# A change to a kernel

A Trainium2 kernel in raw Bass. Each change is traced through the code before it is run; then its result is given, and at the end why.

## The inputs

From the reference program:

~~~python
kernel_name = 'mk_decoder_postln_d1_seqx_r8_ea30e3'
~~~

The reference program's inputs, by name, type and shape:

~~~text
x: float32 [2, 256, 256]
ctx_2048: float32 [2, 512, 256]
mask_BxS2_ik0: int32 [2, 512]
L0_attn_W_in: float32 [256, 768]
L0_attn_b_in: float32 [768]
L0_attn_W_out: float32 [256, 256]
L0_attn_b_out: float32 [256]
L0_attn_gamma: float32 [256]
L0_attn_beta: float32 [256]
L0_xattn_Wq: float32 [256, 256]
L0_xattn_bq: float32 [256]
L0_xattn_Wk: float32 [256, 256]
L0_xattn_bk: float32 [256]
L0_xattn_Wv: float32 [256, 256]
L0_xattn_bv: float32 [256]
L0_xattn_Wo: float32 [256, 256]
L0_xattn_bo: float32 [256]
L0_xattn_ln_gamma: float32 [256]
L0_xattn_ln_beta: float32 [256]
L0_xattn_residual_scale: float32 []
L0_ffn_gate_w: float32 [704, 256]
L0_ffn_up_w: float32 [704, 256]
L0_ffn_down_w: float32 [256, 704]
L0_ffn_gate_s: float32 [704]
L0_ffn_up_s: float32 [704]
L0_ffn_down_s: float32 [256]
~~~

## The kernel

This version passes the check below. Parts that the changes do not touch are left out, as marked.

~~~python
from contextlib import ExitStack
import numpy as np
import concourse.bass as bass
from concourse import mybir
ALU = mybir.AluOpType
ACT = mybir.ActivationFunctionType
F32 = mybir.dt.float32
BF16 = mybir.dt.bfloat16
I32 = mybir.dt.int32
P = 128
B = 2
S = 256
T = 512
D = 256
ROT = D // 2
DC = D // P
TT = S // P
KT = T // P
NH = 16
HD = D // NH
HG = 4
NG = NH // HG
FC = 6
EPS = 1e-5
SCORE_SCALE = 1.0 / np.sqrt(HD)
# ... lines 26 to 29 left out
Q_PARTS = (0, 1, 2, 0, 1, 2, 0, 1)
K_PARTS = (0, 0, 0, 1, 1, 1, 2, 2)
C_GAMMA, C_BETA, C_BIN, C_BQ, C_BK, C_GS, C_US, C_RS = 0, 2, 4, 6, 8, 10, 16, 22
NCOL = 23
R_BKV, R_BOUT, R_BV, R_BO, R_LG, R_LB, R_DS = 0, 512, 768, 1024, 1280, 1536, 1792
NROW = 2048
class Plan:
    def __init__(self, jobs):
        self.at = {}
        self.before = {}
        count = [0] * 8
        last = {}
        for name, banks in jobs:
# ... lines 43 to 45 left out
            for k in banks:
                if k in last and last[k] not in self.before[name]:
                    self.before[name].append(last[k])
# ... lines 49 to 63 stand in the diff
        jobs += [(("scores", b, s), [2 * (s % 2), 2 * (s % 2) + 1]) for s in range(2)]
        for s in range(steps):
            if s + 2 < steps:
                jobs.append((("scores", b, s + 2), [2 * (s % 2), 2 * (s % 2) + 1]))
            if s % KT == 0:
                jobs.append((("pv", b, s // KT), [4 + s // KT % 2]))
            g = s // KT - 1
            if g >= 0 and s % KT == 1:
                jobs.append((("pvt", b, g), [6 + g % 2]))
            if g >= 0 and s % KT == 3 and g % 2 == 1:
# ... lines 74 to 92 left out
def decoder_layer(nc, x, ctx_t, mask_cols, cols, rows, rope_cos, rope_sin, w_in, w_out,
                  wq_t, wk_t, wv_t, wo_t, gate_t, up_t, down_t, out):
    with ExitStack() as stack:
        def sb(name, shape, dt=F32):
            return stack.enter_context(nc.sbuf_tensor(name, shape, dt))
        def sem(name):
            return stack.enter_context(nc.semaphore(name))
        def per_batch(name):
            return [sem(f"{name}{b}") for b in range(B)]
        w_in_sb = sb("w_in_sb", [P, DC, 3 * D])
        w_out_sb = sb("w_out_sb", [P, DC, D])
        wq_sb = sb("wq_sb", [P, DC, D])
        wk_sb = sb("wk_sb", [P, DC, D])
        wv_sb = sb("wv_sb", [P, DC, D])
        wo_sb = sb("wo_sb", [P, DC, D])
        gate_sb = sb("gate_sb", [P, DC, FC * P])
        up_sb = sb("up_sb", [P, DC, FC * P])
        down_sb = sb("down_sb", [P, FC, D])
        col = sb("col", [P, NCOL])
        row = sb("row", [P, NROW])
        cos = sb("cos", [P, TT, ROT])
        sin = sb("sin", [P, TT, ROT])
        mask_sb = sb("mask_sb", [P, B * KT], I32)
        mask_bias = sb("mask_bias", [P, B * KT])
# ... lines 117 to 119 left out
        x_sb = sb("x_sb", [P, B * TT, D])
        x2b = sb("x2b", [P, B * TT, D])
# ... lines 122 to 126 left out
        z = sb("z", [P, B * TT, D])
        z_t = sb("z_t", [P, DC, B * S])
        kv = sb("kv", [P, TT, 2, D])
        turned = sb("turned", [P, TT, 2, ROT])
        crossed = sb("crossed", [P, TT, 2, ROT])
        kv_prod = sb("kv_prod", [P, B, TT, D])
        squares = sb("squares", [P, TT, 2, D], BF16)
        norm_sq = sb("norm_sq", [P, B, TT, 2])
        norm_inv = sb("norm_inv", [P, B, TT, 2])
# ... lines 136 to 142 stand in the diff
        ctx_sb = sb("ctx_sb", [P, DC, B * T])
        k_f = sb("k_f", [P, DC, T])
        k_rest = sb("k_rest", [P, DC, T])
        k_part = [sb(f"k_part{i}", [P, DC, T], BF16) for i in range(3)]
        q_f = sb("q_f", [P, DC, S])
        q_rest = sb("q_rest", [P, DC, S])
        q_part = [sb(f"q_part{i}", [P, DC, S], BF16) for i in range(3)]
        k_stack = sb("k_stack", [P, NH, B * T], BF16)
        q_stack = sb("q_stack", [P, NH, B * S], BF16)
        v_sb = sb("v_sb", [P, B * KT, NH, 32])
        weights = sb("weights", [P, NE, HG, S])
        pv_sb = sb("pv_sb", [P, 2, S])
        total_inv = sb("total_inv", [P, TT, HG])
        ctx_out_t = sb("ctx_out_t", [P, DC, S])
        ctx_out = crossed[:].rearrange("p t a r -> p t (a r)")
        delta = turned[:].rearrange("p t a r -> p t (a r)")
        x2 = x2b[:]
        x2_t = z_t[:]
        silu = k_f[:].rearrange("p c (a s) -> p c a s", a=2)
# ... lines 162 to 171 stand in the diff
        const_ready = sem("const_ready")
        ident_ready = sem("ident_ready")
# ... lines 174 to 180 stand in the diff
        pool_step = sem("pool_step")
        z_ready = per_batch("z_ready")
        crossed_ready = per_batch("crossed_ready")
        prod_ready = per_batch("prod_ready")
# ... lines 185 to 191 stand in the diff
        k_stacked, q_stacked = per_batch("k_stacked"), per_batch("q_stacked")
        clipped = sem("clipped")
        weights_used = sem("weights_used")
        final_ready = sem("final_ready")
        stored = sem("stored")
# ... lines 197 to 199 left out
        def taken(*job):
            banks, n = PLAN.at[job]
            return bank_taken[banks[0]], n
        def bank(*job):
            return PLAN.at[job][0][0]
        def full(*job):
            return bank_filled[bank(*job)], 1
        def take(*job):
            return bank_taken[bank(*job)], 1
        STEPS = NG * KT
        def used(n):
            if n % KT == KT - 1:
                return filled("pv", *divmod(n // KT, NG))
            return weights_used, n - n // KT + 1
        def exp_of(b, s):
            return b * STEPS + s + 1
        block = stack.enter_context(nc.Block())
        @block.sync
# ... lines 218 to 259 stand in the diff
            sp.wait_ge(stored, 16 * B * TT)
        @block.gpsimd
        def _(pool):
            steps = [0]
            def link(ins):
                steps[0] += 1
                ins.then_inc(pool_step, 1)
                pool.wait_ge(pool_step, steps[0])
            nc.gpsimd.memset(power[:], -0.5).then_inc(const_ready, 1)
# ... lines 269 to 276 stand in the diff
                uses[0] += 1
                pool.wait_ge(var_ready, uses[0])
# ... lines 279 to 301 stand in the diff
                pool.wait_ge(*taken("kv", b, 0))
                pool.wait_ge(*taken("kv", b, 1))
                if b > 0:
                    pool.wait_ge(prod_ready[b - 1], 2)
                for odd in range(2):
                    for t in range(TT):
                        last = nc.gpsimd.tensor_tensor(
                            crossed[:, t, :, odd::2], kv[:, t, :, 1 - odd:ROT:2],
                            sin[:, t, odd::2].unsqueeze(1).to_broadcast([P, 2, ROT // 2]), ALU.mult)
                last.then_inc(crossed_ready[b], 1)
            def norms(b):
# ... lines 313 to 335 stand in the diff
                pool.wait_ge(var_ready, uses[0])
                link(nc.gpsimd.tensor_tensor(rstd[:, b, :], var_eps[:, b, :], power[:, 0:TT], ALU.pow))
                nc.gpsimd.tensor_tensor(rstd_rs[:, b, :], rstd[:, b, :],
                                        res2[:, 0:1].to_broadcast([P, TT]), ALU.mult).then_inc(rstd_ready, 1)
# ... lines 340 to 344 left out
            for t in range(TT):
                uses[0] += 1
                pool.wait_ge(var_ready, uses[0])
                nc.gpsimd.tensor_tensor(rstd[:, 1, t:t + 1], var_eps[:, 1, t:t + 1], power[:, 0:1], ALU.pow).then_inc(rstd_ready, 1)
        @block.scalar
        def _(act):
            act.dma_start(col[:], cols).then_inc(loaded["col"], 16)
            act.dma_start(mask_sb[:], mask_cols).then_inc(loaded["mask"], 16)
            def k_bias(b, c):
                act.wait_ge(*filled("k", b, c))
                if b > 0:
                    act.wait_ge(krest_ready[b - 1], 1)
                nc.scalar.activation(k_f[:, c, :], ps[:, bank("k", b, c), :], ACT.Identity,
# ... lines 358 to 372 stand in the diff
                    last = nc.scalar.activation(z_t[:, c, S * b:S * (b + 1)], ps[:, bank("zt", b), S * c:S * (c + 1)],
                                                ACT.Identity, scale=col[:, C_GAMMA + c:C_GAMMA + c + 1],
                                                bias=col[:, C_BETA + c:C_BETA + c + 1])
                last.then_inc(*take("zt", b))
            def square_norms(b):
                if b > 0:
                    act.wait_ge(norms_ready[b - 1], 2 * TT)
                for t in range(TT):
                    act.wait_ge(*taken("kv", b, t))
# ... lines 382 to 397 stand in the diff
                                     ps[:, bank(job, b), :].rearrange("p (c s) -> p c s", c=DC), ACT.Copy).then_inc(*take(job, b))
            def q_bias(b):
                act.wait_ge(*filled("q", b))
                if b > 0:
                    act.wait_ge(qpart_ready[b - 1], 3)
                for c in range(DC):
# ... lines 404 to 414 stand in the diff
                    kt = s % KT
                    e = exp_of(b, s)
                    act.wait_ge(*filled("scores", b, s))
                    if e > NE:
                        act.wait_ge(*used(e - NE - 1))
                    k0 = bank("scores", b, s)
                    nc.scalar.activation(weights[:, (e - 1) % NE], ps[:, k0:k0 + 2, :].rearrange("p a (h s) -> p (a h) s", h=2),
                                         ACT.Exp, scale=SCORE_SCALE,
# ... lines 423 to 428 stand in the diff
                pair[0] += 1
                if pair[0] > 2:
                    before = pair[0] - 3
                    act.wait_ge(*taken("up", before // (FC // 2), before % (FC // 2)))
                for i in range(2):
                    last = nc.scalar.activation(silu[:, (pair[0] - 1) % 2, i, :], ps[:, bank("gate", b, m), S * i:S * (i + 1)], ACT.Silu,
                                         scale=col[:, C_GS + 2 * m + i:C_GS + 2 * m + i + 1])
                last.then_inc(*take("gate", b, m))
# ... lines 437 to 442 left out
        def _(dve):
            steps = [0]
            def link(ins):
# ... lines 446 to 452 stand in the diff
                tiles = list(tiles)
                for t in tiles:
                    last = nc.vector.bn_stats(stats[:, b, t, :], src(t))
                link(last)
                for t in tiles:
                    last = nc.vector.bn_aggr(mean_var[:, b, t, :], stats[:, b, t, :])
                link(last)
                a, z_ = tiles[0], tiles[-1] + 1
# ... lines 461 to 473 stand in the diff
            nc.vector.tensor_scalar(mask_bias[:], mask_sb[:], 0.5, MASKED, ALU.is_le, ALU.mult).then_inc(mask_ready, 1)
            dve.wait_ge(loaded["col"], 16)
# ... lines 476 to 481 stand in the diff
                    if b > 0 and t == 0:
                        dve.wait_ge(norms_ready[b - 1], 2 * TT)
                    nc.vector.tensor_tensor(kv[:, t].rearrange("p a d -> p (a d)"), ps[:, bank("kv", b, t), :],
                                            row[:, R_BKV:R_BKV + 2 * D], ALU.add).then_inc(*take("kv", b, t))
                dve.wait_ge(*taken("kv", b, 0))
                dve.wait_ge(*taken("kv", b, 1))
                for t in range(TT):
                    nc.vector.tensor_tensor(turned[:, t], kv[:, t, :, 0:ROT],
                                            cos[:, t].unsqueeze(1).to_broadcast([P, 2, ROT]), ALU.mult)
                nc.vector.tensor_tensor(kv_prod[:, b, :, ROT:], kv[:, :, 0, ROT:], kv[:, :, 1, ROT:], ALU.mult).then_inc(prod_ready[b], 1)
                dve.wait_ge(prod_ready[b], 1)
                dve.wait_ge(crossed_ready[b], 1)
                link(nc.vector.tensor_tensor(turned[:], turned[:], crossed[:], ALU.add))
                nc.vector.tensor_tensor(kv_prod[:, b, :, 0:ROT], turned[:, :, 0, :], turned[:, :, 1, :], ALU.mult).then_inc(prod_ready[b], 1)
            def gate_queries(b):
                dve.wait_ge(*filled("a", b))
                nc.vector.tensor_scalar(gate_a[:, b, :], ps[:, bank("a", b), 0:DC], 0.5, 0.5,
                                        ALU.mult, ALU.add).then_inc(*take("a", b))
                dve.wait_ge(*taken("a", b))
                dve.wait_ge(*filled("aq", b))
                for c in range(DC):
                    last = nc.vector.tensor_scalar(aq_t[:, c, S * b:S * (b + 1)], ps[:, bank("aq", b), S * c:S * (c + 1)],
                                            col[:, C_BIN + c:C_BIN + c + 1], gate_a[:, b, c:c + 1],
                                            ALU.add, ALU.mult)
                last.then_inc(*take("aq", b))
            def v_bias(b, n):
                dve.wait_ge(*filled("v", b, n))
                dve.wait_ge(v_ones, b + 1)
                for i in range(2):
                    kt = b * KT + 2 * n + i
                    last = nc.vector.tensor_tensor(v_sb[:, kt, :, 0:HD],
# ... lines 513 to 554 stand in the diff
                if n >= 2:
                    dve.wait_ge(*filled("pvt", *divmod(n - 2, NG)))
                nc.vector.tensor_copy(pv_sb[:, n % 2, :], ps[:, bank("pv", b, g), 0:S]).then_inc(*take("pv", b, g))
            def normalise_ctx(b, g):
                dve.wait_ge(*filled("pvt", b, g))
                t_view = ps[:, bank("pvt", b, g), 0:TT * P].rearrange("p (t h r) -> p t h r", t=TT, r=32)
                link(nc.vector.reciprocal(total_inv[:], t_view[:, :, :, HD]))
                for t in range(TT):
                    last = nc.vector.tensor_tensor(
                        ctx_out[:, t, g * HG * HD:(g + 1) * HG * HD].rearrange("p (h d) -> p h d", d=HD),
                        t_view[:, t, :, 0:HD], total_inv[:, t].unsqueeze(2).to_broadcast([P, HG, HD]), ALU.mult)
                last.then_inc(*take("pvt", b, g))
            def take_ctx(b, c):
# ... lines 568 to 570 left out
                nc.vector.tensor_copy(ctx_out_t[:, c, :], ps[:, bank("ctxt", b, c), 0:S]).then_inc(*take("ctxt", b, c))
            def stream2_norm(b):
                dve.wait_ge(*filled("delta", b))
                nc.vector.tensor_tensor(delta, ps[:, bank("delta", b), :].rearrange("p (t d) -> p t d", t=TT),
                                        row_of(R_BO), ALU.add).then_inc(*take("delta", b))
# ... lines 576 to 582 stand in the diff
                link(last)
                link(nc.vector.tensor_tensor(delta, delta, row_of(R_LG), ALU.mult))
                dve.wait_ge(x1b_ready[b], 1)
                link(nc.vector.tensor_tensor(delta, delta, x1b[:, TT * b:TT * (b + 1)], ALU.add))
                moments(b, lambda t: delta[:, t, :])
            def stream2(b):
                normalise(b, lambda t: delta[:, t, :], lambda t: x2[:, TT * b + t, :], x2_ready[b])
            dve.wait_ge(res_ready, 2)
            for b in range(B):
                for s in range(STEPS):
                    e = exp_of(b, s)
# ... lines 594 to 599 stand in the diff
                            take_pv(b, g)
                        elif b > 0:
                            take_pv(b - 1, NG - 1)
                    if g >= 0 and s % KT == 2:
# ... lines 604 to 614 left out
                    if s % KT == 0 and g == 2:
# ... lines 616 to 619 left out
            def gated(b, m):
                dve.wait_ge(*filled("up", b, m))
                pair[0] += 1
                dve.wait_ge(*taken("gate", b, m))
                if b > 0:
                    dve.wait_ge(*filled("down", b - 1, TT - 1))
                for i in range(2):
                    last = nc.vector.scalar_tensor_tensor(out=hidden[:, 2 * m + i, :], in0=ps[:, bank("up", b, m), S * i:S * (i + 1)],
# ... lines 628 to 630 left out
                last.then_inc(*take("up", b, m))
            def output(b, tiles):
                tiles = list(tiles)
                dve.wait_ge(*((x2_ready[B - 1], TT) if b == 0 else (final_ready, TT * b)))
                for t in tiles:
                    dve.wait_ge(*filled("down", b, t))
                    nc.vector.tensor_tensor(delta[:, t, :], ps[:, bank("down", b, t), 0:D], row[:, R_DS:R_DS + D],
                                            ALU.mult).then_inc(*take("down", b, t))
                dve.wait_ge(*taken("down", b, tiles[-1]))
# ... lines 640 to 657 left out
        def _(pe):
            done = []
            def begin(*job):
                assert ORDER[len(done)] == job, (ORDER[len(done)], job)
                done.append(job)
                for earlier in PLAN.before[job]:
                    pe.wait_ge(*taken(*earlier))
            def transposes(job, src, ready, need):
                begin(*job)
                pe.wait_ge(ready, need)
                for c in range(DC):
                    for t in range(TT):
                        last = nc.tensor.transpose(ps[:, bank(*job), S * c + P * t:S * c + P * (t + 1)],
                                                   src[:, TT * job[1] + t, P * c:P * (c + 1)], ident[:])
                last.then_inc(*full(*job))
# ... lines 673 to 678 left out
            def kv_proj(b, t):
                begin("kv", b, t)
                n = TT * b + t
                for i in range(DC):
                    last = nc.tensor.matmul(ps[:, bank("kv", b, t), :], z_t[:, i, P * n:P * (n + 1)],
                                            w_in_sb[:, i, D:3 * D], start=(i == 0), stop=(i == DC - 1))
                last.then_inc(*full("kv", b, t))
            def feature_proj(job, w, src):
                b = job[1]
                begin(*job)
                for c in range(DC):
                    for i in range(DC):
                        last = nc.tensor.matmul(ps[:, bank(*job), S * c:S * (c + 1)], w[:, i, P * c:P * (c + 1)],
                                                src[:, i, S * b:S * (b + 1)], start=(i == 0), stop=(i == DC - 1))
                last.then_inc(*full(*job))
            def token_proj(job, w, src, offset):
                begin(*job)
                for t in range(TT):
                    for i in range(DC):
                        last = nc.tensor.matmul(ps[:, bank(*job), D * t:D * (t + 1)],
                                                src[:, i, offset + P * t:offset + P * (t + 1)], w[:, i, :],
                                                start=(i == 0), stop=(i == DC - 1))
                last.then_inc(*full(*job))
            def similarity(b):
                begin("a", b)
                pe.wait_ge(prod_ready[b], 2)
                pe.wait_ge(pair_ready[b], 1)
                for c in range(DC):
                    for t in range(TT):
                        last = nc.tensor.matmul(ps[:, bank("a", b), c:c + 1], kv_prod[:, b, t, P * c:P * (c + 1)],
                                                pair_inv[:, b, t:t + 1], start=(t == 0), stop=(t == TT - 1))
                last.then_inc(*full("a", b))
            def y_proj(b):
                pe.wait_ge(*taken("aq", b))
                token_proj(("y", b), w_out_sb, aq_t, S * b)
# ... lines 714 to 750 stand in the diff
                k0 = bank("scores", b, s)
                for j in range(HG):
                    h = g * HG + j
                    last = nc.tensor.matmul(ps[:, k0 + j // 2, S * (j % 2):S * (j % 2 + 1)],
                                            k_stack[:, h, T * b + P * kt:T * b + P * (kt + 1)],
                                            q_stack[:, h, S * b:S * (b + 1)], start=True, stop=True)
                last.then_inc(*full("scores", b, s))
            def weigh(b, s):
                g, kt = divmod(s, KT)
# ... lines 760 to 763 left out
                for j in range(HG):
                    last = nc.tensor.matmul(ps[32 * j:32 * (j + 1), bank("pv", b, g), 0:S],
                                            v_sb[:, b * KT + kt, g * HG + j, :], weights[:, (e - 1) % NE, j, :],
                                            start=(kt == 0), stop=(kt == KT - 1))
                last.then_inc(*(full("pv", b, g) if kt == KT - 1 else (weights_used, 1)))
            def transpose_pv(b, g):
                n = b * NG + g
                begin("pvt", b, g)
                pe.wait_ge(*taken("pv", b, g))
                for t in range(TT):
                    last = nc.tensor.transpose(ps[:, bank("pvt", b, g), P * t:P * (t + 1)],
                                               pv_sb[:, n % 2, P * t:P * (t + 1)], ident[:])
                last.then_inc(*full("pvt", b, g))
            def transpose_ctx(b, c):
                begin("ctxt", b, c)
                pe.wait_ge(*taken("pvt", b, 2 * c))
                pe.wait_ge(*taken("pvt", b, 2 * c + 1))
                for t in range(TT):
                    last = nc.tensor.transpose(ps[:, bank("ctxt", b, c), P * t:P * (t + 1)],
                                               ctx_out[:, t, P * c:P * (c + 1)], ident[:])
                last.then_inc(*full("ctxt", b, c))
            def out_proj(b):
                pe.wait_ge(*taken("ctxt", b, 0))
                pe.wait_ge(*taken("ctxt", b, 1))
                token_proj(("delta", b), wo_sb, ctx_out_t, 0)
            pe.wait_ge(loaded["wo"], 16)
            for b in range(B):
                pe.wait_ge(k_stacked[b], 16 * len(K_PARTS))
                pe.wait_ge(q_stacked[b], 16 * len(Q_PARTS))
                pe.wait_ge(*taken("v", b, 0))
                pe.wait_ge(*taken("v", b, 1))
                scores(b, 0)
                scores(b, 1)
                for s in range(STEPS):
# ... lines 798 to 800 left out
                    g = s // KT - 1
                    if g >= 0 and s % KT == 1:
                        transpose_pv(b, g)
                    if g >= 0 and s % KT == 3 and g % 2 == 1:
# ... lines 805 to 814 left out
            def inner(kind, w, b, m):
                begin(kind, b, m)
                for i in range(2):
                    f = 2 * m + i
                    for c in range(DC):
                        last = nc.tensor.matmul(ps[:, bank(kind, b, m), S * i:S * (i + 1)], w[:, c, P * f:P * (f + 1)],
                                                x2_t[:, c, S * b:S * (b + 1)], start=(c == 0), stop=(c == DC - 1))
                last.then_inc(*full(kind, b, m))
            def down(b, t):
                begin("down", b, t)
                for f in range(FC):
                    pe.wait_ge(*taken("up", b, f // 2))
# ... lines 827 to 829 left out
            pe.wait_ge(loaded["gate"], 16)
            pe.wait_ge(loaded["up"], 16)
            pe.wait_ge(*taken("x2t", 0))
# ... lines 833 to 840 left out
            pe.wait_ge(loaded["down"], 16)
# ... lines 842 to 844 left out
            pe.wait_ge(*taken("x2t", 1))
# ... lines 846 to 850 left out
def kernel(x, ctx_2048, mask_BxS2_ik0, L0_attn_W_in, L0_attn_b_in, L0_attn_W_out, L0_attn_b_out,
# ... lines 852 to 867 left out
    rows = np.concatenate([np.asarray(a) for a in (
# ... lines 869 to 899 left out
~~~

## The check

Each version is built for the chip and then run in the instruction-level simulator with its race detector on. The run must end, and the outputs must be finite and agree with the reference within bounds. A version can fail by a data race, a semaphore race, a deadlock, NaN or inf, wrong values, a read of memory that it has not written, or a refusal by the build. The simulator fills memory that was never written with NaN and refuses most reads of bytes that still belong to an earlier tile.

## Change 1, to the kernel above

~~~diff
--- before.py
+++ after.py
@@ -49,15 +49,13 @@
                 last[k] = name
 def plan():
     jobs = [
-        (("k", 0, 0), [0]), (("k", 0, 1), [1]),
-        (("zt", 0), [2]), (("zt", 1), [3]),
-        (("kv", 0, 0), [4]), (("kv", 0, 1), [5]), (("aq", 0), [6]),
-        (("kv", 1, 0), [7]), (("kv", 1, 1), [0]), (("aq", 1), [1]),
-        (("k", 1, 0), [2]), (("a", 0), [3]), (("k", 1, 1), [4]), (("y", 0), [5]),
-        (("v", 0, 0), [7]), (("v", 0, 1), [0]),
-        (("a", 1), [3]), (("y", 1), [2]),
-        (("x1t", 0), [6]), (("v", 1, 0), [4]), (("q", 0), [5]), (("v", 1, 1), [7]),
-        (("x1t", 1), [3]), (("q", 1), [1]),
+        (("zt", 0), [0]), (("kv", 0, 0), [1]), (("kv", 0, 1), [2]), (("zt", 1), [3]), (("aq", 0), [4]),
+        (("kv", 1, 0), [5]), (("kv", 1, 1), [6]), (("aq", 1), [7]),
+        (("k", 0, 0), [0]), (("a", 0), [3]), (("k", 0, 1), [1]), (("y", 0), [2]),
+        (("a", 1), [3]), (("v", 0, 0), [5]), (("y", 1), [6]),
+        (("x1t", 0), [0]), (("v", 0, 1), [1]), (("q", 0), [2]),
+        (("x1t", 1), [3]), (("k", 1, 0), [4]), (("q", 1), [5]), (("k", 1, 1), [7]),
+        (("v", 1, 0), [6]), (("v", 1, 1), [4]),
     ]
     for b in range(B):
         steps = NG * KT
@@ -136,7 +134,6 @@
         pair_inv = sb("pair_inv", [P, B, TT])
         gate_a = sb("gate_a", [P, B, DC])
         aq_t = sb("aq_t", [P, DC, B * S])
-        h1 = sb("h1", [P, TT, D])
         x1 = sb("x1", [P, B * TT, D])
         x1b = sb("x1b", [P, B * TT, D])
         x1_t = sb("x1_t", [P, DC, B * S])
@@ -162,10 +159,10 @@
         hidden = ctx_sb[:].rearrange("p c (f s) -> p (c f) s", s=S)[:, 0:FC]
         final = z[:]
         ps = stack.enter_context(nc.psum_tensor("ps", [P, 8, 512], F32))
-        q_scratch = nc.dram_tensor("q_scratch", (B, 3, D, S), BF16, kind="Internal").ap()
-        k_scratch = nc.dram_tensor("k_scratch", (B, 3, D, T), BF16, kind="Internal").ap()
+        q_scratch = nc.dram_tensor("q_scratch", (B, 3, HD, NH, S), BF16, kind="Internal").ap()
+        k_scratch = nc.dram_tensor("k_scratch", (B, 3, HD, NH, T), BF16, kind="Internal").ap()
         loaded = {n: sem(f"loaded_{n}") for n in
-                  ("x", "col", "row", "cos", "sin", "mask", "ctx0", "ctx1", "wk", "wv", "w_in", "w_out",
+                  ("x0", "x1", "col", "row", "late_row", "cos", "sin", "mask", "ctx0", "ctx1", "wk", "wv", "w_in", "w_out",
                    "wq", "wo", "gate", "up", "down")}
         bank_filled = [sem(f"bank_filled{k}") for k in range(8)]
         bank_taken = [sem(f"bank_taken{k}") for k in range(8)]
@@ -174,7 +171,6 @@
         mask_ready = sem("mask_ready")
         res_ready = sem("res_ready")
         v_ones = sem("v_ones")
-        x2b_ready = sem("x2b_ready")
         var_ready = sem("var_ready")
         rstd_ready = sem("rstd_ready")
         dve_step = sem("dve_step")
@@ -185,7 +181,7 @@
         norms_ready, pair_ready = per_batch("norms_ready"), per_batch("pair_ready")
         x1_ready, x1b_ready, x2_ready = per_batch("x1_ready"), per_batch("x1b_ready"), per_batch("x2_ready")
         kpart_ready, krest_ready = per_batch("kpart_ready"), per_batch("krest_ready")
-        k3_ready = per_batch("k3_ready")
+        k2_ready, k3_ready = per_batch("k2_ready"), per_batch("k3_ready")
         qpart_ready = per_batch("qpart_ready")
         k_stored = [[sem(f"k_stored{b}{i}") for i in range(3)] for b in range(B)]
         q_stored = [[sem(f"q_stored{b}{i}") for i in range(3)] for b in range(B)]
@@ -218,42 +214,51 @@
         def _(sp):
             def by_chunk(a):
                 return a.rearrange("(c p) n -> p c n", p=P)
-            sp.dma_start(x_sb[:], x.rearrange("(t p) d -> p t d", p=P)).then_inc(loaded["x"], 16)
-            sp.dma_start(wk_sb[:], by_chunk(wk_t)).then_inc(loaded["wk"], 16)
-            sp.dma_start(ctx_sb[:, :, 0:T], by_chunk(ctx_t)[:, :, 0:T]).then_inc(loaded["ctx0"], 16)
+            def batch(b, n):
+                return slice(n * b, n * (b + 1))
+            x_v = x.rearrange("(t p) d -> p t d", p=P)
+            sp.dma_start(x_sb[:, batch(0, TT)], x_v[:, batch(0, TT)]).then_inc(loaded["x0"], 16)
             sp.dma_start(w_in_sb[:], by_chunk(w_in)).then_inc(loaded["w_in"], 16)
-            sp.dma_start(row[:], rows.to_broadcast([P, NROW])).then_inc(loaded["row"], 16)
+            sp.dma_start(x_sb[:, batch(1, TT)], x_v[:, batch(1, TT)]).then_inc(loaded["x1"], 16)
+            sp.dma_start(row[:, 0:R_BV], rows[:, 0:R_BV].to_broadcast([P, R_BV])).then_inc(loaded["row"], 16)
             sp.dma_start(cos[:], rope_cos.rearrange("(t p) d -> p t d", p=P)).then_inc(loaded["cos"], 16)
             sp.dma_start(sin[:], rope_sin.rearrange("(t p) d -> p t d", p=P)).then_inc(loaded["sin"], 16)
-            sp.dma_start(ctx_sb[:, :, T:], by_chunk(ctx_t)[:, :, T:]).then_inc(loaded["ctx1"], 16)
+            sp.dma_start(wk_sb[:], by_chunk(wk_t)).then_inc(loaded["wk"], 16)
+            sp.dma_start(ctx_sb[:, :, batch(0, T)], by_chunk(ctx_t)[:, :, batch(0, T)]).then_inc(loaded["ctx0"], 16)
             sp.dma_start(w_out_sb[:], by_chunk(w_out)).then_inc(loaded["w_out"], 16)
             sp.dma_start(wv_sb[:], by_chunk(wv_t)).then_inc(loaded["wv"], 16)
+            sp.dma_start(row[:, R_BV:], rows[:, R_BV:].to_broadcast([P, NROW - R_BV])).then_inc(loaded["late_row"], 16)
             sp.dma_start(wq_sb[:], by_chunk(wq_t)).then_inc(loaded["wq"], 16)
-            def store_parts(scratch, part, ready, stored_, b):
-                for i in range(3):
-                    sp.wait_ge(*ready[i])
-                    sp.dma_start(scratch[b, i].rearrange("(c p) t -> p c t", p=P), part[i][:]).then_inc(stored_[b][i], 16)
-            def stack_up(scratch, parts, stack_sb, width, stored_, stacked, b):
-                for n, i in enumerate(parts):
-                    sp.wait_ge(stored_[b][i], 16)
-                    sp.dma_start(stack_sb[HD * n:HD * (n + 1), :, b * width:(b + 1) * width],
-                                 scratch[b, i].rearrange("(h d) t -> d h t", d=HD)).then_inc(stacked[b], 16)
-            def move_k(b):
-                store_parts(k_scratch, k_part, [(kpart_ready[b], 2), (kpart_ready[b], 4), (k3_ready[b], 1)],
-                            k_stored, b)
-                stack_up(k_scratch, K_PARTS, k_stack, T, k_stored, k_stacked, b)
-            def move_q(b):
-                store_parts(q_scratch, q_part, [(qpart_ready[b], 1), (qpart_ready[b], 2), (qpart_ready[b], 3)],
-                            q_stored, b)
-                stack_up(q_scratch, Q_PARTS, q_stack, S, q_stored, q_stacked, b)
-            move_k(0)
+            sp.dma_start(ctx_sb[:, :, batch(1, T)], by_chunk(ctx_t)[:, :, batch(1, T)]).then_inc(loaded["ctx1"], 16)
             sp.dma_start(wo_sb[:], by_chunk(wo_t)).then_inc(loaded["wo"], 16)
-            move_k(1)
-            move_q(0)
-            move_q(1)
             sp.dma_start(gate_sb[:], by_chunk(gate_t)).then_inc(loaded["gate"], 16)
             sp.dma_start(up_sb[:], by_chunk(up_t)).then_inc(loaded["up"], 16)
             sp.dma_start(down_sb[:], by_chunk(down_t)).then_inc(loaded["down"], 16)
+            def store_part(scratch, part, i, stored_, b):
+                for c in range(DC):
+                    sp.dma_start(scratch[b, i, :, NH // DC * c:NH // DC * (c + 1)].rearrange("d h t -> h d t"),
+                                 part[i][:, c]).then_inc(stored_[b][i], 16)
+            def move_k(b):
+                for i, ready in enumerate([(kpart_ready[b], 2), (k2_ready[b], 1), (k3_ready[b], 1)]):
+                    sp.wait_ge(*ready)
+                    store_part(k_scratch, k_part, i, k_stored, b)
+                for n, i in enumerate(K_PARTS):
+                    sp.wait_ge(k_stored[b][i], 16 * DC)
+                    sp.dma_start(k_stack[HD * n:HD * (n + 1), :, batch(b, T)], k_scratch[b, i]).then_inc(k_stacked[b], 16)
+            def move_q(b):
+                for i in range(3):
+                    sp.wait_ge(qpart_ready[b], i + 1)
+                    store_part(q_scratch, q_part, i, q_stored, b)
+                for i in range(3):
+                    sp.wait_ge(q_stored[b][i], 16 * DC)
+                for n in range(0, len(Q_PARTS), 3):
+                    parts = Q_PARTS[n:n + 3]
+                    sp.dma_start(q_stack[HD * n:HD * (n + len(parts)), :, batch(b, S)],
+                                 q_scratch[b, 0:len(parts)].rearrange("i d h t -> (i d) h t")).then_inc(q_stacked[b], 16)
+            move_k(0)
+            move_q(0)
+            move_q(1)
+            move_k(1)
             for n in range(B * TT):
                 sp.wait_ge(final_ready, n + 1)
                 sp.dma_start(out[n * P:(n + 1) * P, :], final[:, n, :]).then_inc(stored, 16)
@@ -269,8 +274,6 @@
             link(nc.gpsimd.memset(ident[:], 0.0))
             nc.gpsimd.affine_select(out=ident[:], in_=ident[:], compare_op=ALU.not_equal, fill=1.0, base=0,
                                     pattern=[[-1, P]], channel_multiplier=1).then_inc(ident_ready, 1)
-            nc.gpsimd.memset(v_sb[:, 0:KT], 1.0).then_inc(v_ones, 1)
-            nc.gpsimd.memset(v_sb[:, KT:2 * KT], 1.0).then_inc(v_ones, 1)
             pool.wait_ge(const_ready, 1)
             uses = [0]
             def inverse_root(b):
@@ -279,23 +282,17 @@
                 nc.gpsimd.tensor_tensor(rstd[:, b, :], var_eps[:, b, :], power[:, 0:TT], ALU.pow).then_inc(rstd_ready, 1)
             inverse_root(0)
             inverse_root(1)
-            pool.wait_ge(loaded["x"], 16)
-            link(nc.gpsimd.tensor_tensor(x2b[:], x_sb[:], x_sb[:], ALU.add))
-            pool.wait_ge(loaded["row"], 16)
-            def add_b_out(b):
-                nc.gpsimd.tensor_tensor(x2b[:, TT * b:TT * (b + 1)], x2b[:, TT * b:TT * (b + 1)],
-                                        row[:, R_BOUT:R_BOUT + D].unsqueeze(1).to_broadcast([P, TT, D]),
-                                        ALU.add).then_inc(x2b_ready, 1)
+            nc.gpsimd.memset(v_sb[:, 0:KT], 1.0).then_inc(v_ones, 1)
             def k_remainder(b, n):
-                pool.wait_ge(kpart_ready[b], 2 * n + 2)
                 if n == 0:
+                    pool.wait_ge(kpart_ready[b], 2)
                     pool.wait_ge(*taken("k", b, 0))
                     pool.wait_ge(*taken("k", b, 1))
                     nc.gpsimd.tensor_tensor(k_rest[:], k_f[:], k_part[0][:], ALU.subtract).then_inc(krest_ready[b], 1)
                 else:
-                    pool.wait_ge(krest_ready[b], 1)
+                    pool.wait_ge(k2_ready[b], 1)
                     if b > 0:
-                        pool.wait_ge(k_stored[b - 1][2], 16)
+                        pool.wait_ge(k_stored[b - 1][2], 16 * DC)
                     nc.gpsimd.tensor_tensor(k_part[2][:], k_rest[:], k_part[1][:], ALU.subtract).then_inc(k3_ready[b], 1)
             def cross_terms(b):
                 pool.wait_ge(loaded["sin"], 16)
@@ -313,23 +310,23 @@
                 pool.wait_ge(norms_ready[b], 2 * TT)
                 link(nc.gpsimd.tensor_tensor(norm_inv[:, b], norm_sq[:, b], power[:, 0:4].rearrange("p (a c) -> p a c", a=2), ALU.pow))
                 nc.gpsimd.tensor_tensor(pair_inv[:, b], norm_inv[:, b, :, 0], norm_inv[:, b, :, 1], ALU.mult).then_inc(pair_ready[b], 1)
-            k_remainder(0, 0)
-            add_b_out(0)
-            k_remainder(0, 1)
             cross_terms(0)
             norms(0)
-            add_b_out(1)
             cross_terms(1)
             norms(1)
-            k_remainder(1, 0)
+            nc.gpsimd.memset(v_sb[:, KT:2 * KT], 1.0).then_inc(v_ones, 1)
+            k_remainder(0, 0)
             inverse_root(0)
-            k_remainder(1, 1)
+            k_remainder(0, 1)
             inverse_root(1)
+            pool.wait_ge(loaded["late_row"], 16)
             for b in range(B):
                 pool.wait_ge(x1_ready[b], 2)
                 nc.gpsimd.tensor_tensor(x1b[:, TT * b:TT * (b + 1)], x1[:, TT * b:TT * (b + 1)],
                                         row[:, R_LB:R_LB + D].unsqueeze(1).to_broadcast([P, TT, D]),
                                         ALU.add).then_inc(x1b_ready[b], 1)
+            k_remainder(1, 0)
+            k_remainder(1, 1)
             pool.wait_ge(res_ready, 2)
             def after_cross(b):
                 uses[0] += 1
@@ -358,15 +355,8 @@
                                      bias=col[:, C_BK + c:C_BK + c + 1]).then_inc(*take("k", b, c))
                 act.wait_ge(*taken("k", b, c))
                 if b > 0:
-                    act.wait_ge(k_stored[b - 1][0], 16)
+                    act.wait_ge(k_stored[b - 1][0], 16 * DC)
                 nc.scalar.activation(k_part[0][:, c, :], k_f[:, c, :], ACT.Copy).then_inc(kpart_ready[b], 1)
-            def k_second(b):
-                act.wait_ge(krest_ready[b], 1)
-                if b > 0:
-                    act.wait_ge(k_stored[b - 1][1], 16)
-                    act.wait_ge(k3_ready[b - 1], 1)
-                for c in range(DC):
-                    nc.scalar.activation(k_part[1][:, c, :], k_rest[:, c, :], ACT.Copy).then_inc(kpart_ready[b], 1)
             def z_scale(b):
                 act.wait_ge(*filled("zt", b))
                 for c in range(DC):
@@ -382,16 +372,6 @@
                     for n in range(2):
                         nc.scalar.activation(squares[:, t, n, :], kv[:, t, n, :], ACT.Square,
                                              accum_out=norm_sq[:, b, t, n:n + 1]).then_inc(norms_ready[b], 1)
-            act.wait_ge(loaded["col"], 16)
-            k_bias(0, 0)
-            k_bias(0, 1)
-            z_scale(0)
-            z_scale(1)
-            k_second(0)
-            square_norms(0)
-            square_norms(1)
-            k_bias(1, 0)
-            k_bias(1, 1)
             def copy_t(job, b, dst):
                 act.wait_ge(*filled(job, b))
                 nc.scalar.activation(dst[:, :, S * b:S * (b + 1)],
@@ -404,11 +384,20 @@
                     last = nc.scalar.activation(q_f[:, c, :], ps[:, bank("q", b), S * c:S * (c + 1)], ACT.Identity,
                                          bias=col[:, C_BQ + c:C_BQ + c + 1])
                 last.then_inc(*take("q", b))
-            k_second(1)
+            nc.scalar.preload_act_table(ACT.Exp)
+            act.wait_ge(loaded["col"], 16)
+            z_scale(0)
+            z_scale(1)
+            square_norms(0)
+            square_norms(1)
+            k_bias(0, 0)
+            k_bias(0, 1)
             copy_t("x1t", 0, x1_t)
             q_bias(0)
             copy_t("x1t", 1, x1_t)
+            k_bias(1, 0)
             q_bias(1)
+            k_bias(1, 1)
             act.wait_ge(mask_ready, 1)
             for b in range(B):
                 for s in range(STEPS):
@@ -423,6 +412,7 @@
                                          bias=mask_bias[:, b * KT + kt:b * KT + kt + 1]).then_inc(*take("scores", b, s))
                     if b == 1 and s == 15:
                         copy_t("x2t", 0, x2_t)
+            nc.scalar.preload_act_table(ACT.Silu)
             pair = [0]
             def silus(b, m):
                 act.wait_ge(*filled("gate", b, m))
@@ -446,7 +436,7 @@
                 steps[0] += 1
                 ins.then_inc(dve_step, 1)
                 dve.wait_ge(dve_step, steps[0])
-            roots = [0]
+            roots, root_of = [0], [0] * B
             def row_of(start, width=D):
                 return row[:, start:start + width].unsqueeze(1).to_broadcast([P, TT, width])
             def moments(b, src, scale=None, eps=EPS, tiles=range(TT)):
@@ -461,13 +451,14 @@
                 nc.vector.tensor_scalar(var_eps[:, b, a:z_], mean_var[:, b, a:z_, 1], 1.0 if scale is None else scale,
                                         eps, ALU.mult, ALU.add).then_inc(var_ready, 1)
                 roots[0] += 1
+                root_of[b] = roots[0]
             def normalise(b, src, dst, ready, factor=rstd, tiles=range(TT)):
-                dve.wait_ge(rstd_ready, roots[0])
+                dve.wait_ge(rstd_ready, root_of[b])
                 for t in tiles:
                     nc.vector.tensor_scalar(dst(t), src(t), mean_var[:, b, t, 0:1], factor[:, b, t:t + 1],
                                             ALU.subtract, ALU.mult).then_inc(ready, 1)
-            dve.wait_ge(loaded["x"], 16)
             for b in range(B):
+                dve.wait_ge(loaded[f"x{b}"], 16)
                 moments(b, lambda t: x_sb[:, TT * b + t, :])
                 normalise(b, lambda t: x_sb[:, TT * b + t, :], lambda t: z[:, TT * b + t, :], z_ready[b])
             dve.wait_ge(loaded["mask"], 16)
@@ -476,6 +467,11 @@
             nc.vector.tensor_scalar(res2[:, 0:1], col[:, C_RS:C_RS + 1], 0.0, 0.3, ALU.max, ALU.min).then_inc(res_ready, 1)
             dve.wait_ge(res_ready, 1)
             nc.vector.tensor_tensor(res2[:, 1:2], res2[:, 0:1], res2[:, 0:1], ALU.mult).then_inc(res_ready, 1)
+            dve.wait_ge(loaded["row"], 16)
+            for t in range(B * TT):
+                last = nc.vector.scalar_tensor_tensor(out=x2b[:, t], in0=x_sb[:, t], scalar=2.0,
+                                                      in1=row[:, R_BOUT:R_BOUT + D], op0=ALU.mult, op1=ALU.add)
+            link(last)
             def first_attention(b):
                 for t in range(TT):
                     dve.wait_ge(*filled("kv", b, t))
@@ -513,42 +509,52 @@
                                             ps[:, bank("v", b, n), D * i:D * (i + 1)].rearrange("p (h d) -> p h d", d=HD),
                                             row[:, R_BV:R_BV + D].rearrange("p (h d) -> p h d", d=HD), ALU.add)
                 last.then_inc(*take("v", b, n))
-            def stream1(b):
+            def stream1_sum(b):
+                h1 = x2b[:, TT * b:TT * (b + 1)]
                 dve.wait_ge(*filled("y", b))
-                dve.wait_ge(x2b_ready, b + 1)
-                nc.vector.tensor_tensor(h1[:], ps[:, bank("y", b), :].rearrange("p (t d) -> p t d", t=TT),
-                                        x2b[:, TT * b:TT * (b + 1)], ALU.add).then_inc(*take("y", b))
+                nc.vector.tensor_tensor(h1, ps[:, bank("y", b), :].rearrange("p (t d) -> p t d", t=TT), h1,
+                                        ALU.add).then_inc(*take("y", b))
                 dve.wait_ge(*taken("y", b))
-                moments(b, lambda t: h1[:, t, :])
-                normalise(b, lambda t: h1[:, t, :], lambda t: x1[:, TT * b + t, :], x1_ready[b])
+                moments(b, lambda t: x2b[:, TT * b + t, :])
+            def stream1_norm(b):
+                normalise(b, lambda t: x2b[:, TT * b + t, :], lambda t: x1[:, TT * b + t, :], x1_ready[b])
+            def k_second(b):
+                dve.wait_ge(krest_ready[b], 1)
+                if b > 0:
+                    dve.wait_ge(k_stored[b - 1][1], 16 * DC)
+                    dve.wait_ge(k3_ready[b - 1], 1)
+                nc.vector.tensor_copy(k_part[1][:], k_rest[:]).then_inc(k2_ready[b], 1)
             def split_q(b):
                 dve.wait_ge(*taken("q", b))
                 if b > 0:
-                    dve.wait_ge(q_stored[b - 1][0], 16)
+                    dve.wait_ge(q_stored[b - 1][0], 16 * DC)
                 nc.vector.tensor_copy(q_part[0][:], q_f[:]).then_inc(qpart_ready[b], 1)
                 dve.wait_ge(qpart_ready[b], 1)
                 link(nc.vector.tensor_tensor(q_rest[:], q_f[:], q_part[0][:], ALU.subtract))
                 if b > 0:
-                    dve.wait_ge(q_stored[b - 1][1], 16)
+                    dve.wait_ge(q_stored[b - 1][1], 16 * DC)
                 nc.vector.tensor_copy(q_part[1][:], q_rest[:]).then_inc(qpart_ready[b], 1)
                 dve.wait_ge(qpart_ready[b], 2)
                 if b > 0:
-                    dve.wait_ge(q_stored[b - 1][2], 16)
+                    dve.wait_ge(q_stored[b - 1][2], 16 * DC)
                 nc.vector.tensor_tensor(q_part[2][:], q_rest[:], q_part[1][:], ALU.subtract).then_inc(qpart_ready[b], 1)
-            dve.wait_ge(loaded["row"], 16)
             dve.wait_ge(loaded["cos"], 16)
             first_attention(0)
             first_attention(1)
             gate_queries(0)
-            stream1(0)
+            stream1_sum(0)
+            gate_queries(1)
+            stream1_norm(0)
+            k_second(0)
+            dve.wait_ge(loaded["late_row"], 16)
             v_bias(0, 0)
+            stream1_sum(1)
             v_bias(0, 1)
-            gate_queries(1)
-            stream1(1)
+            stream1_norm(1)
+            split_q(0)
+            split_q(1)
             v_bias(1, 0)
-            split_q(0)
             v_bias(1, 1)
-            split_q(1)
             def take_pv(b, g):
                 n = b * NG + g
                 dve.wait_ge(*filled("pv", b, g))
@@ -576,7 +582,7 @@
                 dve.wait_ge(*taken("delta", b))
                 moments(b, lambda t: delta[:, t, :], scale=res2[:, 1:2])
             def stream2_sum(b):
-                dve.wait_ge(rstd_ready, roots[0])
+                dve.wait_ge(rstd_ready, root_of[b])
                 for t in range(TT):
                     last = nc.vector.tensor_scalar(delta[:, t, :], delta[:, t, :], mean_var[:, b, t, 0:1], rstd_rs[:, b, t:t + 1],
                                                    ALU.subtract, ALU.mult)
@@ -594,6 +600,8 @@
                     dve.wait_ge(*taken("scores", b, s))
                     w = weights[:, (e - 1) % NE].rearrange("p h s -> p (h s)")
                     nc.vector.tensor_scalar(w, w, E_HIGH, E_LOW, ALU.min, ALU.max).then_inc(clipped, 1)
+                    if b == 0 and s == 2:
+                        k_second(1)
                     g = s // KT - 1
                     if s % KT == 0:
                         if g >= 0:
@@ -714,37 +722,40 @@
             def q_proj(b):
                 pe.wait_ge(*taken("x1t", b))
                 feature_proj(("q", b), wq_sb, x1_t)
+            pe.wait_ge(ident_ready, 1)
+            transposes(("zt", 0), z, z_ready[0], 2)
+            pe.wait_ge(loaded["w_in"], 16)
+            pe.wait_ge(*taken("zt", 0))
+            kv_proj(0, 0)
+            kv_proj(0, 1)
+            transposes(("zt", 1), z, z_ready[1], 2)
+            feature_proj(("aq", 0), w_in_sb, z_t)
+            pe.wait_ge(*taken("zt", 1))
+            kv_proj(1, 0)
+            kv_proj(1, 1)
+            feature_proj(("aq", 1), w_in_sb, z_t)
             pe.wait_ge(loaded["wk"], 16)
             pe.wait_ge(loaded["ctx0"], 16)
             k_proj(0, 0)
+            similarity(0)
             k_proj(0, 1)
-            pe.wait_ge(ident_ready, 1)
-            transposes(("zt", 0), z, z_ready[0], 2)
-            transposes(("zt", 1), z, z_ready[1], 2)
-            pe.wait_ge(loaded["w_in"], 16)
-            for b in range(B):
-                pe.wait_ge(*taken("zt", b))
-                kv_proj(b, 0)
-                kv_proj(b, 1)
-                feature_proj(("aq", b), w_in_sb, z_t)
+            pe.wait_ge(loaded["w_out"], 16)
+            y_proj(0)
+            similarity(1)
+            pe.wait_ge(loaded["wv"], 16)
+            token_proj(("v", 0, 0), wv_sb, ctx_sb, 0)
+            y_proj(1)
+            transposes(("x1t", 0), x1, x1_ready[0], 2)
+            token_proj(("v", 0, 1), wv_sb, ctx_sb, S)
+            pe.wait_ge(loaded["wq"], 16)
+            q_proj(0)
+            transposes(("x1t", 1), x1, x1_ready[1], 2)
             pe.wait_ge(loaded["ctx1"], 16)
             k_proj(1, 0)
-            similarity(0)
+            q_proj(1)
             k_proj(1, 1)
-            pe.wait_ge(loaded["w_out"], 16)
-            y_proj(0)
-            pe.wait_ge(loaded["wv"], 16)
-            token_proj(("v", 0, 0), wv_sb, ctx_sb, 0)
-            token_proj(("v", 0, 1), wv_sb, ctx_sb, S)
-            similarity(1)
-            y_proj(1)
-            transposes(("x1t", 0), x1, x1_ready[0], 2)
             token_proj(("v", 1, 0), wv_sb, ctx_sb, T)
-            pe.wait_ge(loaded["wq"], 16)
-            q_proj(0)
             token_proj(("v", 1, 1), wv_sb, ctx_sb, T + S)
-            transposes(("x1t", 1), x1, x1_ready[1], 2)
-            q_proj(1)
             def scores(b, s):
                 g, kt = divmod(s, KT)
                 begin("scores", b, s)
~~~

### Trace

1. Hunks in the diff's order.
 - Plan: the first 24 PSUM jobs get a new order and new banks.
 - `h1` is dropped.
 - `q_scratch`/`k_scratch` become (B, 3, HD, NH, width). `loaded` gains x0, x1 and late_row. `x2b_ready` goes and `k2_ready` comes.
 - SP: split loads of x and row, new store and stack DMAs, move order k0, q0, q1, k1.
 - Pool: v_ones memsets moved, x2b work removed, `k_remainder` waits on `k2_ready`, order changed.
 - ACT: `k_second` removed, order changed, two `preload_act_table` calls.
 - DVE: `root_of`, x2b computed here, `stream1` split, `k_second` added (b=1 at scores step 2), order changed.
 - PE: new job order.

2. Plan against PE order. The plan gives zt0, kv00, kv01, zt1, aq0, kv10, kv11, aq1, k00, a0, k01, y0, a1, v00, y1, x1t0, v01, q0, x1t1, k10, q1, k11, v10, v11. PE calls the same 24 in that order, so `assert ORDER[len(done)] == job` holds. Bank predecessors: k00 follows zt0 on bank 0, a0 follows zt1 on 3, y0 follows kv01 on 2, x1t0 follows k00 on 0, k10 follows aq0 on 4, v11 follows k10 on 4. Each is taken by an ACT or DVE instruction that PE waits for through `PLAN.before`. The banks are covered.

3. Does the row split leave a read before its load? `row[:, 0:R_BV]` is columns 0..767, which holds R_BKV (0..511) and R_BOUT (512..767). DVE waits `loaded["row"]` before the new x2b loop. R_BV is read in `v_bias`, after `dve.wait_ge(loaded["late_row"], 16)`. R_LB on Pool follows its own late_row wait. For x, `dve.wait_ge(loaded[f"x{b}"], 16)` runs for both batches before x2b reads `x_sb[:, t]`, t = 0..3.

4. x2b in place. The new `scalar_tensor_tensor` has both SBUF inputs starting at partition 0, and `link(last)` waits for its completion. `stream1_sum` adds y into x2b in place, and `taken("y", b)` is awaited before `bn_stats`. `x2` aliases x2b but is written much later on DVE, after `stream1_norm` read it. No reader is left without a wait.

5. Root counters. Moments run as x batch 0 (1), x batch 1 (2), `stream1_sum(0)` (3), `stream1_sum(1)` (4). `stream1_norm(0)` waits for rstd_ready >= 3, and Pool gives the third in `inverse_root(0)`, after `k_remainder(0, 0)`. That needs `kpart_ready[0]` at 2 from ACT `k_bias(0, 0..1)`, which PE feeds before y1. `stream1_norm(1)` waits for 4, from Pool after `k_remainder(0, 1)`, which needs `k2_ready[0]`; DVE issues `k_second(0)` earlier. No cycle.

6. k buffers for batch 1. `k_bias(1, c)` waits for `krest_ready[0]` and k_stored[0][0] >= 32; `store_part` issues DC = 2 DMAs of 16, giving 32. `k_second(1)` waits for k_stored[0][1] >= 32 and `k3_ready[0]`. Pool overwrites k_rest in `k_remainder(1, 0)` only after its own `k_remainder(0, 1)`, which had waited for `k2_ready[0]`, so DVE's read is done. Counts and order agree here.

7. Store shapes. `scratch[b, i, :, 8*c:8*(c+1)]` rearranged to h d t is [8, 16, T], against `part[i][:, c]` of [128, T]. Both have 128*T elements, and partition p = 16*h + d matches in flat order. The Trainium skill's DMA page describes copies whose two sides have their dims split differently, so the chip takes this. What the builder's shape check says is not on any printed line. The data lands as d, h, t.

8. Stack counts. For k, the loop over K_PARTS issues 8 DMAs of 16, so `k_stacked[b]` ends at 128. PE has `pe.wait_ge(k_stacked[b], 16 * len(K_PARTS))`, which is 128. Equal.

9. For q the new loop is `for n in range(0, len(Q_PARTS), 3)` with len 8, so n = 0, 3, 6. n = 0: parts (0,1,2), partitions 0..47. n = 3: parts (0,1,2), partitions 48..95. n = 6: parts (0,1), partitions 96..127. The view `"i d h t -> (i d) h t"` has i stride HD*NH*S and d stride NH*S, so it merges into 48 or 32 rows, and the data covers all 128 partitions correctly. Each DMA ends in `.then_inc(q_stacked[b], 16)`, so `q_stacked[b]` ends at 3*16 = 48.

10. Who waits on it? The printed PE line, outside every hunk, is `pe.wait_ge(q_stacked[b], 16 * len(Q_PARTS))`, which is 128. Before the change eight DMAs gave 128. Could another increment fill the gap of 80? The semaphores are per batch, and the only printed increment is the one in `move_q`; SP's body stands wholly in the diff apart from the final store wait. The Trainium skill's DMA page has a copy raise its semaphore by 16 over all engines in total, not 16 for each former slice. The value stops at 48.

11. Consequence. PE reaches b = 0, passes `k_stacked[0]` at 128, and stays at `q_stacked[0]` >= 128. `scores(0, 0)` is never issued. ACT waits for `filled("scores", 0, 0)`; DVE waits for `taken("scores", 0, 0)` and so never reaches `k_second(1)` at s == 2. SP finishes q0 and q1, then stalls in `move_k(1)` on `k2_ready[1]`. Pool stalls on the same in `k_remainder(1, 1)`. No engine can release another.

12. Remaining places. v_ones is incremented only by Pool, in order, and `v_bias` waits for b + 1. Moving `k_second(1)` to s == 2 of batch 0 is sound by itself, since `move_k(1)` is the last move on SP and batch 0's scores do not need it. `preload_act_table` takes no tile.

13. Weighing. Every earlier wait traced is met and no earlier race appears. The shortfall of 48 against 128 on `q_stacked[0]` does not depend on the schedule and comes before any score is computed. The forecast is a hang, with the builder's view of the store shapes and the preload as the small remaining doubt.

Verdict before the run: it deadlocks (chance of passing: 3 in 100).

### Result

The version deadlocked.

~~~text
DeadlockException: Deadlock detected!
simulate(): machine quiescent with 12 timeline(s) still parked — deadlock:
  Core 0: PE is stuck at I-951 (EventSemaphore, just before kernel.py:765): q_stacked0 (Sem184) is 48 and must be >= 128. Everything found on this core that adds to it has run; SP I-108 (DMACopy, kernel.py:256) is the last in program order.
  Core 0: SP is stuck at I-128 (DMACopy, kernel.py:239): k2_ready1 (Sem165) is 0 and must be >= 1. DVE I-565 (TensorCopy, kernel.py:526) would add 1, but comes 4 instructions after I-557, where DVE is stuck.
  Core 0: DVE is stuck at I-557 (TensorScalarPtr, kernel.py:602): bank_taken0 (Sem127) is 3 and must be >= 4. ACT I-295 (Activation, kernel.py:410) would add 1, but ACT is stuck at it; 18 more instructions would add to it.
  Core 0: PL is stuck at I-216 (EventSemaphore, just before kernel.py:296): k2_ready1 
~~~

## Trying a fix

Steps 9 to 11 found this fault. The message's `q_stacked0` at 48 is step 9's three stack DMAs, and its 128 is PE's `16 * len(Q_PARTS)`. SP on `k2_ready1` and DVE on `bank_taken0` are step 11's followers. PE must count the loop's DMAs.

~~~diff
--- before.py
+++ after.py
@@ -801,5 +801,5 @@
             for b in range(B):
                 pe.wait_ge(k_stacked[b], 16 * len(K_PARTS))
-                pe.wait_ge(q_stacked[b], 16 * len(Q_PARTS))
+                pe.wait_ge(q_stacked[b], 16 * len(range(0, len(Q_PARTS), 3)))
                 pe.wait_ge(*taken("v", b, 0))
                 pe.wait_ge(*taken("v", b, 1))
~~~

The range has three members, so PE waits for 48 in each batch, the full total of its three DMAs, and no partial count can pass. `k_stacked` keeps eight DMAs and 128. Once scores start, DVE reaches `k_second(1)`, which frees Pool and SP for `move_k(1)`. Code after the hang now runs for the first time; a hidden race there or wrong stacked values remain the risk, but the traced orders and shapes hold. Chance of passing: 90 in 100.

The patched version passed the check.

The pass confirms that 48 is a count PE can reach, and that nothing behind the hang fails this check; the patched version was not run on a chip. The patch cures the fault: PE still waits for every stack DMA of a batch, and nothing of the change is given up.

## Why change 1 failed

A wait for at least a count passes only if the increments that are issued can add up to it. By the DMA page of the Trainium skill, a completed DMA raises its semaphore by its full increment, here 16, however many partitions it fills. Before the change, `move_q` issued one stack DMA per entry of `Q_PARTS`, so PE's `len(Q_PARTS)` was exact.

On a chip. It would hang as well, because nothing else in the kernel raises `q_stacked[0]`; not run.

The trace in hindsight. The forecast before the run was right, and steps 9 to 11 decided it. In step 6, the claim that Pool overwrites k_rest "only after its own `k_remainder(0, 1)`, which had waited for `k2_ready[0]`" is borne out by the printed order. Step 12's placing of `k_second(1)` fits the patched version, which keeps it and passed. The doubts left in steps 7 and 13 about the store shapes and the preload are settled for the builder and the simulator: the failing version was built, SP ran the q stack DMAs that wait on the stores, and the patched version, which keeps the stores and the preloads, passed. Step 7's "so the chip takes this" remains an inference about these stores from SBUF, since no version was run on a chip.

To carry over. When a change merges several DMAs that count on one semaphore into fewer, recount the increments and compare them with every wait on that semaphore, including waits on other engines that the diff does not touch.
